# A change to a kernel

A Trainium2 kernel in raw Bass. Each change is traced through the code before it is run; then its result is given, and at the end why.

## The inputs

From the reference program:

~~~python
kernel_name = 'mk_seq_postln_d1_jaxref_r8_8c2ba1'
~~~

The reference program's inputs, by name, type and shape:

~~~text
L0_attn_tokens: float32 [8, 512, 128]
L0_attn_norm_w: float32 [128]
L0_attn_Wq: float32 [128, 1024]
L0_attn_Wkv: float32 [128, 2048]
L0_attn_Wo: float32 [1024, 128]
L0_attn_q_gamma: float32 [16, 64]
L0_attn_k_gamma: float32 [16, 64]
L0_ffn_rms_w: float32 [128]
L0_ffn_gate_w: float32 [8, 128]
L0_ffn_W1: float32 [8, 128, 512]
L0_ffn_b1: float32 [8, 512]
L0_ffn_W2: float32 [8, 512, 128]
L0_ffn_b2: float32 [8, 128]
~~~

## The kernel

This version passes the check below. Parts that the changes do not touch are left out, as marked.

~~~python
from contextlib import ExitStack
import concourse.bass as bass
import concourse.mybir as mybir
F32 = mybir.dt.float32
F32R = mybir.dt.float32r
I32 = mybir.dt.int32
ALU = mybir.AluOpType
ACT = mybir.ActivationFunctionType
AX_X = mybir.AxisListType.X
P = 128
D = 128
HEADS, DH = 16, 64
BATCHES, SEQ = 8, 512
TOKENS = BATCHES * SEQ
PAIRS = HEADS // 2
GROUPS = BATCHES * PAIRS
QT = SEQ // P
TILES = TOKENS // P
EXPERTS, FF = 8, 512
FK = FF // P
PART_TOKEN_TILES = (TILES - QT, QT)
PART_SLOT_TILES = tuple(t + EXPERTS - 1 for t in PART_TOKEN_TILES)
A_TILES, SLOT_TILES = PART_SLOT_TILES[0], sum(PART_SLOT_TILES)
PART_DRAM_TILES = tuple(EXPERTS * t + EXPERTS - 1 for t in PART_TOKEN_TILES)
DRAM_TILES = sum(PART_DRAM_TILES)
LEAD_TILES = 15
ROUND_TILES = 9
LOOP_ROUNDS = (A_TILES - LEAD_TILES) // ROUND_TILES
REST_TILES = range(LEAD_TILES + LOOP_ROUNDS * ROUND_TILES, SLOT_TILES)
ZERO_TILES = 32
ZEROS_STORED = 16 * -(-DRAM_TILES // ZERO_TILES)
CLAMP = 50.0
EPS_ATTN = 1.1920928955078125e-07
EPS_FFN = 1e-6
EPS_LN = 1e-5
TINY = 1e-24
NORM_CHUNKS = [range(0, 4 * QT), range(4 * QT, 7 * QT), range(7 * QT, 8 * QT)]
RSQRT_MAGIC = float(0x5F3759DF)
class Steps:
    def __init__(self, engine, sem):
        self.engine, self.sem, self.n = engine, sem, 0
    def restart(self):
        self.engine.sem_clear(self.sem)
        self.n = 0
    def after(self, instruction):
        instruction.then_inc(self.sem, 1)
        self.n += 1
        self.engine.wait_ge(self.sem, self.n)
def build(nc, tokens, norm_w, wq, wkv, wo, q_gamma, k_gamma, rms_w, gate_w, w1, b1, w2, b2, out):
    sorted_x = nc.dram_tensor("sorted_x", [DRAM_TILES * P, D], F32, kind="Internal").ap()
    sorted_ys = [nc.dram_tensor(f"sorted_y{part}", [n * P, D], F32, kind="Internal").ap()
                 for part, n in enumerate(PART_SLOT_TILES)]
    with ExitStack() as ctx:
        def sb(name, shape, dt=F32):
            return ctx.enter_context(nc.sbuf_tensor(name, shape, dt))
        def sem(name):
            return ctx.enter_context(nc.semaphore(name))
        w_hi = sb("w_hi", [P, PAIRS, 3 * P], F32R)
        w_lo = sb("w_lo", [P, PAIRS, 3 * P], F32R)
        w_o = sb("w_o", [P, PAIRS, D])
        w_1 = sb("w_1", [P, EXPERTS, FF])
        w_2 = sb("w_2", [P, EXPERTS, FK * D])
        b_1 = sb("b_1", [P, EXPERTS, FF])
        b_2 = sb("b_2", [P, EXPERTS, D])
        gate_t = sb("gate_t", [P, EXPERTS])
# ... lines 66 to 70 left out
        ones = sb("ones", [P, P])
        before = sb("before", [P, P])
        count_i = sb("count_i", [P, 64], I32)
        count = sb("count", [P, 64])
# ... lines 75 to 115 left out
        slot_f = sb("slot_f", [P, QT])
        batch_slot = sb("batch_slot", [P, QT], I32)
        next_slot = sb("next_slot", [P, EXPERTS])
        slot = sb("slot", [P, TILES], I32)
        score = sb("score", [P, TILES])
        row_f = sb("row_f", [P, TILES])
        row = sb("row", [P, TILES], I32)
        n_tiles = sb("n_tiles", [P, EXPERTS])
        ends = sb("ends", [P, EXPERTS])
        owner_f = sb("owner_f", [P, A_TILES])
        owner = sb("owner", [P, SLOT_TILES], I32)
        place_f = sb("place_f", [P, A_TILES])
        place = sb("place", [P, SLOT_TILES], I32)
        sq_flat = sq[:].rearrange("p a b -> p (a b)")
        ra, rb = sq_flat[:, 0:TILES * EXPERTS], sq_flat[:, TILES * EXPERTS:2 * TILES * EXPERTS]
        cmp_n, cmp_s = sq_flat[:, 0:A_TILES * EXPERTS], sq_flat[:, 2 * TILES * EXPERTS:(2 * TILES + A_TILES) * EXPERTS]
        w_f = pr[:, 1, :, :].rearrange("p a b -> p (a b)")[:, 0:PAIRS * 3 * P].rearrange("p (c n) -> p c n", c=PAIRS)
        p0 = pr[:, 0, :, :].rearrange("p a b -> p (a b)")
        p1 = pr[:, 1, :, :].rearrange("p a b -> p (a b)")
        pre = [p0[:, m * FF:(m + 1) * FF] for m in range(3)]
        hid = [p0[:, (3 + m) * FF:(4 + m) * FF] for m in range(3)]
        xs = [p0[:, 6 * FF + m * P:6 * FF + (m + 1) * P] for m in range(3)]
        xst = [p0[:, 6 * FF + (3 + m) * P:6 * FF + (4 + m) * P] for m in range(3)]
        th = [p1[:, m * FF:(m + 1) * FF] for m in range(3)]
        ht_sb = p1[:, 3 * FF:4 * FF]
        ys = [p1[:, 4 * FF + m * P:4 * FF + (m + 1) * P] for m in range(3)]
        yr = at[:].rearrange("p c n -> p (c n)").rearrange("p (t d) -> p t d", d=D)
        ps = ctx.enter_context(nc.psum_tensor("ps", [P, 8, 512], F32))
        S = [ps[:, 2 * k:2 * k + 2, :] for k in range(2)]
        AV, DEN, XA, XB = ps[:, 4, :], ps[:, 5, :], ps[:, 6, :], ps[:, 7, :]
        U = [ps[:, m, :] for m in range(3)]
        HT, Y, XST = ps[:, 3, :], ps[:, 4, 0:D], ps[:, 6, 0:P]
        x0_loaded, x_loaded = sem("x0_loaded"), sem("x_loaded")
        w_first_loaded, w_loaded, cols_loaded = sem("w_first_loaded"), sem("w_loaded"), sem("cols_loaded")
        wo_loaded, ffn_loaded = sem("wo_loaded"), sem("ffn_loaded")
        w_first_split, w_split = sem("w_first_split"), sem("w_split")
        zeroed = sem("zeroed")
        zeros_stored = sem("zeros_stored")
        made, consts_ready, scale_ready = sem("made"), sem("consts_ready"), sem("scale_ready")
        dve_steps, pool_steps = sem("dve_steps"), sem("pool_steps")
        xh_ready, xt_transposed = sem("xh_ready"), sem("xt_transposed")
        xt_hi_ready, xt_ready = sem("xt_hi_ready"), sem("xt_ready")
        qk_projected = sem("qk_projected")
        squared, qk_scaled = sem("squared"), sem("qk_scaled")
        squares_summed = sem("squares_summed")
        v_projected, v_copied = sem("v_projected"), sem("v_copied")
        q_transposed, qt_hi_ready, qt_ready = sem("q_transposed"), sem("qt_hi_ready"), sem("qt_ready")
        k_transposed, kt_hi_ready, kt_ready = sem("k_transposed"), sem("kt_hi_ready"), sem("kt_ready")
        scored, tanh_done, exp_done = sem("scored"), sem("tanh_done"), sem("exp_done")
        pv_done, sums_ready, den_done, at_ready = sem("pv_done"), sem("sums_ready"), sem("den_done"), sem("at_ready")
        wo_done, x1_ready = sem("wo_done"), sem("x1_ready")
        xq_ready, xq_transposed, xrt_ready = sem("xq_ready"), sem("xq_transposed"), sem("xrt_ready")
        logits_done, logits_copied = sem("logits_done"), sem("logits_copied")
        hot_ready, ranked, ranks_copied = sem("hot_ready"), sem("ranked"), sem("ranks_copied")
        slots_ready = sem("slots_ready")
        next_slot_ready, xq_free = sem("next_slot_ready"), sem("xq_free")
        scattered = sem("scattered")
        rows_known, owners_ready = sem("rows_known"), sem("owners_ready")
        shifted_ready, score_exp_done = sem("shifted_ready"), sem("score_exp_done")
        xs_loaded = [sem(f"xs_loaded{m}") for m in range(3)]
        y_stored = [sem(f"y_stored{m}") for m in range(3)]
        xs_transposed, xst_ready, up_done = sem("xs_transposed"), sem("xst_ready"), sem("up_done")
        pre_ready, th_ready, hid_ready = sem("pre_ready"), sem("th_ready"), sem("hid_ready")
        h_transposed, ht_copied, down_done, y_ready = sem("h_transposed"), sem("ht_copied"), sem("down_done"), sem("y_ready")
        gathered = [sem(f"gathered{n}") for n in range(TILES // QT)]
        norm_ready = sem("norm_ready")
        out_ready, out_stored = sem("out_ready"), sem("out_stored")
        block = ctx.enter_context(nc.Block())
        LEAD = 4
        ROUNDS = BATCHES - 1
        def total(i, k, each, plus):
            n = each * k + plus
            return n if i is None else i * (each * PAIRS) + n
        def batch(i, k, plus=0):
            n = k // PAIRS + plus
            return n if i is None else i + n
        def experts(engine, s, n):
            _, values = nc.values_load_multi_w_load_instructions(
                owner[0:1, bass.ds(s, n)], engines=[engine], min_val=0, max_val=EXPERTS - 1)
            return values
        @block.sync
        def _(sp):
            xv = tokens.rearrange("(t p) d -> p t d", p=P)
            sp.dma_start(x[:, 0:QT, :], xv[:, 0:QT, :]).then_inc(x0_loaded, 16)
            for n, w in enumerate((wq, wkv[:, 0:HEADS * DH], wkv[:, HEADS * DH:2 * HEADS * DH])):
                sp.dma_start(w_f[:, 0, n * P:(n + 1) * P], w[:, 0:P]).then_inc(w_first_loaded, 16)
# ... lines 202 to 219 left out
            sp.wait_ge(zeros_stored, ZEROS_STORED)
            sp.dma_start(b_1[:].rearrange("p e f -> p (e f)"), b1.to_broadcast([P, EXPERTS * FF])).then_inc(ffn_loaded, 16)
            sp.dma_start(b_2[:].rearrange("p e f -> p (e f)"), b2.to_broadcast([P, EXPERTS * D])).then_inc(ffn_loaded, 16)
            def load(s, m):
                t = sp.value_load(place[0:1, bass.ds(s, 1)], min_val=0, max_val=DRAM_TILES - 1)
                sp.dma_start(xs[m % 3], sorted_x[bass.ds(t * P, P), :]).then_inc(xs_loaded[m % 3], 16)
# ... lines 226 to 229 left out
            for m in range(3):
                load(m, m)
            with sp.Fori(1, A_TILES // 3) as i:
                for m in range(3):
                    sp.wait_ge(xs_transposed, i * 3 + m - 2)
                    load(i * 3 + m, m)
            for s in range(A_TILES - A_TILES % 3, A_TILES):
                sp.wait_ge(xs_transposed, s - 2)
                load(s, s)
            sp.wait_ge(owners_ready, 2)
            sp.wait_ge(scattered, 16 * TILES)
            for s in range(A_TILES, SLOT_TILES):
                sp.wait_ge(xs_transposed, s - 2)
                load(s, s)
# ... lines 244 to 248 left out
            sp.wait_ge(out_stored, 16 * len(NORM_CHUNKS))
        @block.gpsimd
        def _(pool):
            steps = Steps(pool, pool_steps)
            nc.gpsimd.memset(ident[:], 0.0).then_inc(made, 1)
            nc.gpsimd.memset(ones[:], 1.0).then_inc(made, 1)
            nc.gpsimd.iota(count_i[:], pattern=[[1, 64]], base=0, channel_multiplier=0).then_inc(made, 1)
            pool.wait_ge(made, 3)
            nc.gpsimd.affine_select(out=ident[:], in_=ident[:], compare_op=ALU.not_equal, fill=1.0, base=0,
                                    pattern=[[-1, P]], channel_multiplier=1).then_inc(consts_ready, 1)
            nc.gpsimd.affine_select(out=before[:], in_=ones[:], compare_op=ALU.is_gt, fill=0.0, base=0,
                                    pattern=[[1, P]], channel_multiplier=-1).then_inc(consts_ready, 1)
            nc.gpsimd.memset(zeros, 0.0).then_inc(zeroed, 1)
            def body(i, k, first=False):
                pair = pr[:, k % 2, :, :]
                pool.wait_ge(exp_done, total(i, k, 2, 1))
                steps.after(nc.gpsimd.tensor_tensor(pair_sums[:, 0, :], pair[:, 0, :], pair[:, 1, :], ALU.add))
                pool.wait_ge(exp_done, total(i, k, 2, 2))
                steps.after(nc.gpsimd.tensor_tensor(pair_sums[:, 1, :], pair[:, 2, :], pair[:, 3, :], ALU.add))
                if not first:
                    pool.wait_ge(den_done, total(i, k, 1, 0))
                nc.gpsimd.tensor_tensor(sums[:], pair_sums[:, 0, :], pair_sums[:, 1, :], ALU.add).then_inc(sums_ready, 1)
                if k % PAIRS == 3 and k > PAIRS:
                    scatter(batch(i, k))
                pool.wait_ge(sums_ready, total(i, k, 1, 1))
            def scatter(n):
                pool.wait_ge(slots_ready, n)
                nc.gpsimd.tensor_tensor(next_slot[:], next_slot[:], incl[:, :, QT - 1], ALU.add).then_inc(next_slot_ready, 1)
                pool.wait_ge(zeros_stored, ZEROS_STORED)
                for t in range(QT):
                    nc.gpsimd.indirect_dma_start(
                        out=sorted_x, out_offset=bass.IndirectOffsetOnAxis(ap=batch_slot[:, t:t + 1], axis=0),
                        in_=xq[:, t, :], in_offset=None).then_inc(scattered, 16)
                pool.wait_ge(scattered, n * (16 * QT))
                pool.sem_inc(xq_free, 1)
            pool.wait_ge(w_split, 2)
            nc.gpsimd.tensor_tensor(w_lo[:, 1:PAIRS, :], w_f[:, 1:PAIRS, :], w_hi[:, 1:PAIRS, :].bitcast(F32),
                                    ALU.subtract).then_inc(w_split, 1)
            for k in range(LEAD):
                body(None, k, first=k == 0)
            with pool.Fori(0, ROUNDS) as i:
                steps.restart()
                for k in range(LEAD, LEAD + PAIRS):
                    body(i, k)
            steps.restart()
            for k in range(GROUPS - LEAD, GROUPS):
                body(None, k)
            scatter(BATCHES)
            first = 0
            for part in range(2):
                stored = A_TILES if part == 0 else SLOT_TILES
                for m in range(3):
                    pool.wait_ge(y_stored[m], 16 * len(range(m, stored, 3)))
                pool.wait_ge(rows_known, part + 1)
                for t in range(first, first + PART_TOKEN_TILES[part]):
                    nc.gpsimd.indirect_dma_start(
                        out=yr[:, t, :], out_offset=None, in_=sorted_ys[part],
                        in_offset=bass.IndirectOffsetOnAxis(ap=row[:, t:t + 1], axis=0)).then_inc(gathered[t // QT], 16)
                first += PART_TOKEN_TILES[part]
        @block.scalar
        def _(act):
            def squares(i, k, first=False):
                act.wait_ge(qk_projected, total(i, k, 1, 1))
                if not first:
                    act.wait_ge(squares_summed, total(i, k, 1, 0))
                nc.scalar.activation(sq[:].rearrange("p a b -> p (a b)"),
                                     ps[:, 6:8, :].rearrange("p a b -> p (a b)"), ACT.Square).then_inc(squared, 1)
            def copy_v(g, half, copies):
                act.wait_ge(v_projected, copies)
                nc.scalar.activation(v[:, g % 4:g % 4 + 2, 2 * half:2 * half + 2, :].rearrange("p g t d -> p t g d"),
                                     DEN.rearrange("p (t g d) -> p t g d", t=2, g=2), ACT.Copy).then_inc(v_copied, 1)
            def tanh(i, k, j):
                act.wait_ge(scored, total(i, k, 4, j + 1))
                nc.scalar.activation(pr[:, k % 2, j, :], S[j % 2].rearrange("p a b -> p (a b)"), ACT.Tanh,
                                     scale=1.0 / CLAMP).then_inc(tanh_done, 1)
            def exps(i, k, half):
                act.wait_ge(tanh_done, total(i, k, 4, 2 * half + 2))
                w = pr[:, k % 2, 2 * half:2 * half + 2, :].rearrange("p a b -> p (a b)")
                nc.scalar.activation(w, w, ACT.Exp, scale=CLAMP / DH ** 0.5).then_inc(exp_done, 1)
            def high(dst, src, scale, done):
                nc.scalar.activation(dst, src, ACT.Copy, scale=scale).then_inc(done, 1)
            def high_q(i, k):
                act.wait_ge(q_transposed, total(i, k, 1, 1))
                high(qt_hi[:, k % 2, :], XB, scale_qk[:, 0, k % PAIRS:k % PAIRS + 1], qt_hi_ready)
            def high_k(i, k):
                act.wait_ge(k_transposed, total(i, k, 1, 1))
                high(kt_hi[:, k % 2, :], XA, scale_qk[:, 1, k % PAIRS:k % PAIRS + 1], kt_hi_ready)
            def high_xt(n):
                act.wait_ge(xt_transposed, n)
                high(xt_hi[:], DEN, norm_col[:, 0:1], xt_hi_ready)
            def router_steps(c, n):
                if c == 1:
                    act.wait_ge(xq_transposed, n)
                    high(xrt[:], DEN, rms_col[:, 0:1], xrt_ready)
                if c == 2:
                    act.wait_ge(logits_done, n)
                    high(batch_logits[:].rearrange("p a b -> p (a b)"), DEN[:, 0:QT * EXPERTS], 1.0, logits_copied)
                if c == 3:
                    act.wait_ge(ranked, n)
                    high(ranks[:].rearrange("p a e t -> p (a e t)"), DEN[:, 0:2 * QT * EXPERTS], 1.0, ranks_copied)
            def body(i, k, first=False, prepare=True, score_next=True):
                c, done = k % PAIRS, k >= PAIRS
                if score_next:
                    if not first:
                        act.wait_ge(pv_done, total(i, k, 1, 0))
                        act.wait_ge(sums_ready, total(i, k, 1, 0))
                    tanh(i, k + 1, 0)
                if prepare:
                    squares(i, k + 2)
                if score_next:
                    tanh(i, k + 1, 1)
                if done and c in (2, 3):
                    router_steps(c, batch(i, k))
                if score_next:
                    exps(i, k + 1, 0)
                    tanh(i, k + 1, 2)
                if prepare:
                    copy_v(k + 2 - k % 2, k % 2, total(i, k, 1, 3))
                    high_q(i, k + 2)
                    high_k(i, k + 2)
                if score_next:
                    tanh(i, k + 1, 3)
                if done and c == 1:
                    router_steps(c, batch(i, k))
                if c == 5 and k < GROUPS - LEAD:
                    high_xt(batch(i, k, 2))
                if score_next:
                    exps(i, k + 1, 1)
            act.wait_ge(made, 2)
            nc.scalar.activation(warm[:], ones[:, 0:1], ACT.Tanh)
            act.wait_ge(w_first_loaded, 48)
            high(w_hi[:, 0, :], w_f[:, 0, :], 1.0, w_split)
# ... lines 381 to 384 left out
            act.wait_ge(scale_ready, 1)
            squares(None, 0, first=True)
            high_q(None, 0)
            high_k(None, 0)
            squares(None, 1)
            tanh(None, 0, 0)
            tanh(None, 0, 1)
            high_q(None, 1)
            high_k(None, 1)
            copy_v(0, 0, 1)
            exps(None, 0, 0)
            tanh(None, 0, 2)
            copy_v(0, 1, 2)
            tanh(None, 0, 3)
            exps(None, 0, 1)
            act.wait_ge(w_split, 3)
            for k in range(LEAD):
                body(None, k, first=k == 0)
            with act.Fori(0, ROUNDS) as i:
                for k in range(LEAD, LEAD + PAIRS):
                    body(i, k)
            for k in range(GROUPS - LEAD, GROUPS):
                body(None, k, prepare=k + 2 < GROUPS, score_next=k + 1 < GROUPS)
            def move_xst(s, m):
                act.wait_ge(xs_transposed, s + 1)
                high(xst[m % 3], XST, rms_col[:, 0:1], xst_ready)
            def tanh_pre(s, m):
                act.wait_ge(pre_ready, s + 1)
                nc.scalar.activation(th[m % 3], pre[m % 3], ACT.Tanh, scale=0.5).then_inc(th_ready, 1)
            def store(s, m, part):
                act.wait_ge(y_ready, s + 1)
                act.dma_start(sorted_ys[part][bass.ds((s - part * A_TILES) * P, P), :], ys[m % 3]).then_inc(y_stored[m % 3], 16)
            def tile(s, m, first=False, ahead2=True, ahead3=True, part=0):
                act.wait_ge(h_transposed, s + 1)
                if not first:
                    act.wait_ge(down_done, s)
                nc.scalar.activation(ht_sb, HT, ACT.Copy, scale=0.5).then_inc(ht_copied, 1)
                if ahead3:
                    move_xst(s + 3, m + 3)
                if ahead2:
                    tanh_pre(s + 2, m + 2)
                if not first:
                    store(s - 1, m + 2, part)
            for s in range(3):
                move_xst(s, s)
            act.wait_ge(pv_done, GROUPS)
            act.wait_ge(sums_ready, GROUPS)
            tanh_pre(0, 0)
            tanh_pre(1, 1)
            for s in range(LEAD_TILES):
                tile(s, s, first=s == 0)
                if s in (8, 9, 12):
                    router_steps({8: 1, 9: 2, 12: 3}[s], BATCHES)
                if s == 12:
                    act.wait_ge(shifted_ready, 1)
                    nc.scalar.activation(rb, ra, ACT.Exp).then_inc(score_exp_done, 1)
            with act.Fori(0, LOOP_ROUNDS) as i:
                for k in range(ROUND_TILES):
                    tile(i * ROUND_TILES + (LEAD_TILES + k), k)
            for s in REST_TILES:
                tile(s, s, ahead2=s + 2 < SLOT_TILES, ahead3=s + 3 < SLOT_TILES, part=int(s > A_TILES))
            store(SLOT_TILES - 1, SLOT_TILES - 1, 1)
            for n, tiles in enumerate(NORM_CHUNKS):
                act.wait_ge(norm_ready, n + 1)
                for t in tiles:
                    last = nc.scalar.activation(yr[:, t, :], yr[:, t, :], ACT.Identity, bias=ss[:, t:t + 1],
                                                scale=rs[:, t:t + 1])
                last.then_inc(out_ready, 1)
        @block.vector
        def _(dve):
            V = nc.vector
            steps = Steps(dve, dve_steps)
            def rsqrt(cols):
                y, s, a, b = rs[:, cols], ss[:, cols], na[:, cols], nb[:, cols]
                steps.after(V.tensor_scalar(y.bitcast(I32), s.bitcast(I32), -0.5, RSQRT_MAGIC, ALU.mult, ALU.add))
                steps.after(V.tensor_tensor(a, y, s, ALU.mult))
                steps.after(V.tensor_tensor(b, a, y, ALU.mult))
                steps.after(V.scalar_tensor_tensor(a, b, -10.0 / 3.0, b, ALU.add, ALU.mult))
                steps.after(V.scalar_tensor_tensor(y, a, 5.0, y, ALU.add, ALU.mult))
                steps.after(V.scalar_tensor_tensor(a, y, -0.5 * 0.375 ** 3, s, ALU.mult, ALU.mult))
                steps.after(V.tensor_tensor(b, a, y, ALU.mult))
                steps.after(V.scalar_tensor_tensor(y, b, 1.5 * 0.375, y, ALU.add, ALU.mult))
            HEAD_COLS = slice(0, 16)
            ROW_COLS = slice(16, 16 + QT)
            def rows_squares(rows, eps):
                tmp = den_t[:].rearrange("p (a b) -> p a b", b=D)
                steps.after(V.tensor_tensor(tmp, rows, rows, ALU.mult))
                steps.after(V.tensor_reduce(ss[:, ROW_COLS], tmp, AX_X, ALU.add))
                steps.after(V.tensor_scalar(ss[:, ROW_COLS], ss[:, ROW_COLS], 1.0 / D, eps, ALU.mult, ALU.add))
            def centre(rows):
                steps.after(V.tensor_reduce(ss[:, ROW_COLS], rows, AX_X, ALU.add))
                steps.after(V.tensor_scalar(ss[:, ROW_COLS], ss[:, ROW_COLS], 1.0 / D, None, ALU.mult))
                steps.after(V.tensor_tensor(rows, rows, ss[:, ROW_COLS].unsqueeze(2).to_broadcast([P, QT, D]), ALU.subtract))
            def scale_heads(i, k, first=False):
                dve.wait_ge(squared, total(i, k, 1, 1))
                V.tensor_reduce(ss[:, HEAD_COLS], sq[:].rearrange("p a (h d) -> p (a h) d", d=DH), AX_X,
# ... lines 481 to 483 left out
                rsqrt(HEAD_COLS)
                if not first:
                    dve.wait_ge(k_transposed, total(i, k, 1, 0))
                for half, bank in enumerate((XA, XB)):
                    V.tensor_tensor(qk[:, 2 * half:2 * half + 2, :].rearrange("p a (h d) -> p (a h) d", d=DH),
                                    bank.rearrange("p (a d) -> p a d", d=DH),
                                    rs[:, 8 * half:8 * half + 8].unsqueeze(2).to_broadcast([P, 8, DH]),
                                    ALU.mult).then_inc(qk_scaled, 1)
            def low(dst, src, scale, hi, done):
                V.scalar_tensor_tensor(dst, src, scale, hi.bitcast(F32), ALU.mult, ALU.subtract).then_inc(done, 1)
            def low_q(i, k):
                dve.wait_ge(qt_hi_ready, total(i, k, 1, 1))
                low(qt_lo[:, k % 2, :], XB, scale_qk[:, 0, k % PAIRS:k % PAIRS + 1], qt_hi[:, k % 2, :], qt_ready)
            def low_k(i, k):
                dve.wait_ge(kt_hi_ready, total(i, k, 1, 1))
                low(kt_lo[:, k % 2, :], XA, scale_qk[:, 1, k % PAIRS:k % PAIRS + 1], kt_hi[:, k % 2, :], kt_ready)
            def low_xt(n):
                dve.wait_ge(xt_hi_ready, n)
                low(xt_lo[:], DEN, norm_col[:, 0:1], xt_hi[:], xt_ready)
            def normalise(i, k):
                dve.wait_ge(den_done, total(i, k, 1, 1))
                steps.after(V.transpose(den_t[:], DEN))
                steps.after(V.reciprocal(den_r[:], den_t[:].rearrange("p (a b) -> p a b", b=32)[:, :, 0]))
                steps.after(V.transpose(den_t[:].rearrange("p (a b) -> p a b", b=32),
                                        den_r[:].unsqueeze(2).to_broadcast([P, SEQ // 32, 32])))
                V.tensor_tensor(at[:, k % PAIRS, :], AV, den_t[:], ALU.mult).then_inc(at_ready, 1)
                dve.wait_ge(at_ready, total(i, k, 1, 1))
            def x_squares(b):
                rows_squares(x[:, bass.ds(b * QT, QT), :], EPS_ATTN)
            def x_hat(b):
                rows = x[:, bass.ds(b * QT, QT), :]
                rsqrt(ROW_COLS)
                V.tensor_tensor(xh[:], rows, rs[:, ROW_COLS].unsqueeze(2).to_broadcast([P, QT, D]),
                                ALU.mult).then_inc(xh_ready, 1)
            def residual(b, n, transposed):
                dve.wait_ge(xt_transposed, transposed)
                dve.wait_ge(wo_done, n)
                V.tensor_tensor(xh[:].rearrange("p a b -> p (a b)"),
                                x[:, bass.ds(b * QT, QT), :].rearrange("p a b -> p (a b)"), DEN,
                                ALU.add).then_inc(x1_ready, 1)
            def layer_norm_1(b):
                steps.after(V.tensor_tensor(x[:, bass.ds(b * QT, QT), :], xh[:],
                                            rs[:, ROW_COLS].unsqueeze(2).to_broadcast([P, QT, D]), ALU.mult))
            def router_squares(b):
                rows_squares(x[:, bass.ds(b * QT, QT), :], EPS_FFN)
            def router_rows(b, n):
                dve.wait_ge(xq_free, n)
                rows = x[:, bass.ds(b * QT, QT), :]
                V.tensor_tensor(xq[:], rows, rs[:, ROW_COLS].unsqueeze(2).to_broadcast([P, QT, D]),
                                ALU.mult).then_inc(xq_ready, 1)
# ... lines 534 to 547 left out
            def assign(b, n):
# ... lines 549 to 559 left out
                V.tensor_copy(batch_slot[:], slot_f[:]).then_inc(slots_ready, 1)
            def body(i, k, prepare=True):
                c, done = k % PAIRS, k >= PAIRS
                n = batch(i, k)
                ahead = k < GROUPS - LEAD
                if c == 1 and done:
                    router_squares(batch(i, k, -1))
                if c == 4 and ahead:
                    x_squares(batch(i, k, 1))
                if prepare:
                    scale_heads(i, k + 2)
                if c == 0 and done:
                    residual(batch(i, k, -1), n, batch(i, k, 1))
                    dve.wait_ge(x1_ready, n)
                    centre(xh[:])
                    rows_squares(xh[:], EPS_LN)
                    rsqrt(ROW_COLS)
                    layer_norm_1(batch(i, k, -1))
                if c == 1 and done:
                    rsqrt(ROW_COLS)
                    router_rows(batch(i, k, -1), n)
                if c == 2 and done:
                    choose(batch(i, k, -1), n)
                if c == 3 and done:
                    assign(batch(i, k, -1), n)
                if c == 4 and ahead:
                    x_hat(batch(i, k, 1))
                if prepare:
                    low_q(i, k + 2)
                    low_k(i, k + 2)
                if c == 5 and ahead:
                    low_xt(batch(i, k, 2))
                normalise(i, k)
# ... lines 593 to 611 left out
            dve.sem_inc(xq_free, 1)
            scale_heads(None, 0, first=True)
            low_q(None, 0)
            low_k(None, 0)
# ... lines 616 to 619 left out
            for k in range(LEAD):
                body(None, k)
            with dve.Fori(0, ROUNDS) as i:
                steps.restart()
                for k in range(LEAD, LEAD + PAIRS):
                    body(i, k)
            steps.restart()
            def slot_tiles(part):
                per_expert, n_slot = PART_TOKEN_TILES[part], PART_SLOT_TILES[part]
                s0 = part * A_TILES
                base = part * PART_DRAM_TILES[0]
                firsts, numbers = first_slots[:, part, :], count[:, 0:n_slot]
# ... lines 632 to 655 left out
            def token_rows(part):
                per_expert, t0 = PART_TOKEN_TILES[part], part * PART_TOKEN_TILES[0]
                base = part * PART_DRAM_TILES[0]
                firsts = first_slots[:, part, :]
                tokens_ = slice(t0, t0 + per_expert)
                te7 = lambda a: a[:, 0:per_expert * (EXPERTS - 1)].rearrange("p (t e) -> p t e", e=EXPERTS - 1)
                by_token = [P, per_expert, EXPERTS - 1]
                steps.after(V.tensor_tensor(te7(ra), slot[:, tokens_].unsqueeze(2).to_broadcast(by_token),
                                            firsts[:, 1:EXPERTS].unsqueeze(1).to_broadcast(by_token), ALU.is_ge))
                steps.after(V.tensor_tensor(te7(rb), te7(ra), n_tiles[:, 0:EXPERTS - 1].unsqueeze(1).to_broadcast(by_token),
                                            ALU.mult))
                steps.after(V.tensor_reduce(row_f[:, tokens_], te7(rb), AX_X, ALU.add))
                steps.after(V.tensor_scalar(row_f[:, tokens_], row_f[:, tokens_], -float(P), -float(base * P),
                                            ALU.mult, ALU.add))
                V.tensor_tensor(row[:, tokens_], row_f[:, tokens_], slot[:, tokens_], ALU.add).then_inc(rows_known, 1)
                dve.wait_ge(rows_known, part + 1)
            for k in range(GROUPS - LEAD, GROUPS):
                body(None, k, prepare=k + 2 < GROUPS)
                if k == GROUPS - 3:
                    slot_tiles(0)
                    token_rows(0)
            dve.wait_ge(ffn_loaded, 64)
            DVE = mybir.EngineType.DVE
            def hidden_pre(s, m, e):
                dve.wait_ge(up_done, s + 1)
                V.tensor_tensor(pre[m % 3], U[m % 3], b_1[:, bass.ds(e, 1), :].rearrange("p a b -> p (a b)"),
                                ALU.add).then_inc(pre_ready, 1)
            def hidden(s, m):
                dve.wait_ge(th_ready, s + 1)
                V.scalar_tensor_tensor(hid[m % 3], th[m % 3], 1.0, pre[m % 3], ALU.add, ALU.mult).then_inc(hid_ready, 1)
            def tile_out(s, m, e, stored=None):
                dve.wait_ge(down_done, s + 1)
                if stored is not None:
                    dve.wait_ge(y_stored[m % 3], stored)
                V.tensor_tensor(ys[m % 3], Y, b_2[:, bass.ds(e, 1), :].rearrange("p a b -> p (a b)"),
                                ALU.add).then_inc(y_ready, 1)
            def tile(s, k, known, stored=None, before=True, ahead1=True, ahead2=True, ahead3=True):
                if before:
                    tile_out(s - 1, k + 2, known[k - 1], stored)
                if ahead1:
                    hidden(s + 1, k + 1)
                if ahead3:
                    known[k + 3], = experts(DVE, s + 3, 1)
                if ahead2:
                    hidden_pre(s + 2, k + 2, known[k + 2])
            def router_softmax():
                te = lambda a: a.rearrange("p (t e) -> p t e", e=EXPERTS)
                V.tensor_tensor(te(ra), logits[:], top[:].unsqueeze(2).to_broadcast([P, TILES, EXPERTS]),
                                ALU.subtract).then_inc(shifted_ready, 1)
            def top_score():
                dve.wait_ge(score_exp_done, 1)
                steps.after(V.tensor_reduce(score[:], rb.rearrange("p (t e) -> p t e", e=EXPERTS), AX_X, ALU.add))
                steps.after(V.reciprocal(score[:], score[:]))
            def row_stats(b):
                tiles = range(b * QT, (b + 1) * QT)
                dve.wait_ge(gathered[b], 16 * QT)
                for t in tiles:
                    last = V.scalar_tensor_tensor(yr[:, t, :], yr[:, t, :], score[:, t:t + 1], x[:, t, :], ALU.mult, ALU.add)
                steps.after(last)
                for t in tiles:
                    last = V.bn_stats(stats[:, t - tiles.start, :], yr[:, t, :])
                steps.after(last)
                for t in tiles:
                    last = V.bn_aggr(mv[:, t, :], stats[:, t - tiles.start, :])
                steps.after(last)
            known = dict(enumerate(experts(DVE, 0, 3)))
            hidden_pre(0, 0, known[0])
            hidden(0, 0)
            hidden_pre(1, 1, known[1])
            last = BATCHES - 1
            residual(last, BATCHES, BATCHES)
            dve.wait_ge(x1_ready, BATCHES)
            for s in range(LEAD_TILES):
                if s == 1:
                    centre(xh[:])
                if s == 2:
                    rows_squares(xh[:], EPS_LN)
                if s in (3, 6):
                    rsqrt(ROW_COLS)
                if s == 4:
                    layer_norm_1(last)
                if s == 5:
                    router_squares(last)
                if s == 7:
                    router_rows(last, BATCHES)
                if s == 11:
                    choose(last, BATCHES)
                if s == 12:
                    router_softmax()
                if s == 13:
                    top_score()
                if s == 14:
                    assign(last, BATCHES)
                    slot_tiles(1)
                tile(s, s, known, stored=16 * ((s - 1) // 3) if s >= 4 else None, before=s >= 1)
            with dve.Fori(0, LOOP_ROUNDS) as i:
                s0 = i * ROUND_TILES + LEAD_TILES
                known = dict(zip(range(-1, 3), experts(DVE, s0 - 1, 4)))
                for k in range(ROUND_TILES):
                    tile(s0 + k, k, known, stored=i * (16 * ROUND_TILES // 3) + 16 * ((LEAD_TILES + k - 1) // 3),
                         ahead3=k + 1 < ROUND_TILES)
            s0 = REST_TILES.start
            known = dict(zip(range(s0 - 1, s0 + 3), experts(DVE, s0 - 1, 4)))
            early = {39: 0, 41: 1, 43: 2, 45: 3}
            for s in REST_TILES:
                if s == A_TILES + 1:
                    token_rows(1)
                tile(s, s, known, stored=16 * ((s - 1) // 3), ahead1=s + 1 < SLOT_TILES, ahead2=s + 2 < SLOT_TILES,
                     ahead3=s + 3 < SLOT_TILES)
                if s in early:
                    row_stats(early[s])
            tile_out(SLOT_TILES - 1, SLOT_TILES - 1, known[SLOT_TILES - 1], stored=16 * ((SLOT_TILES - 1) // 3))
            for n, tiles in enumerate(NORM_CHUNKS):
                w = slice(tiles.start, tiles.stop)
                for b in range(tiles.start // QT, tiles.stop // QT):
                    if b not in early.values():
                        row_stats(b)
                steps.after(V.tensor_scalar(ss[:, w], mv[:, w, 1], 1.0, EPS_LN, ALU.mult, ALU.add))
                rsqrt(w)
                V.scalar_tensor_tensor(ss[:, w], mv[:, w, 0], -1.0, rs[:, w], ALU.mult, ALU.mult).then_inc(norm_ready, 1)
                dve.wait_ge(norm_ready, n + 1)
        @block.tensor
        def _(pe):
            mm = nc.tensor.matmul
            def split_mm(out_, lhs_hi, lhs_lo, rhs_hi, rhs_lo):
                mm(out_, lhs_lo, rhs_hi, start=True, stop=False)
                mm(out_, lhs_hi, rhs_lo, start=False, stop=False)
                return mm(out_, lhs_hi, rhs_hi, start=False, stop=True)
            def project_qk(i, k, b, first=False):
                pe.wait_ge(xt_ready, b)
                if not first:
                    pe.wait_ge(kt_ready, total(i, k, 1, 0))
                    pe.wait_ge(qt_ready, total(i, k, 1, 0))
# ... lines 789 to 794 left out
            def project_v(k, half):
                c = k % PAIRS
                for t in (0, 1):
                    rows = slice((2 * half + t) * P, (2 * half + t + 1) * P)
                    last = split_mm(DEN[:, t * 2 * P:(t + 1) * 2 * P], xt_hi[:, rows], xt_lo[:, rows],
                                    w_hi[:, c:c + 2, 2 * P:3 * P], w_lo[:, c:c + 2, 2 * P:3 * P])
                last.then_inc(v_projected, 1)
            def transpose_qk(i, k):
                pe.wait_ge(qk_scaled, total(i, k, 2, 2))
                for bank, cols, done in ((XB, slice(0, P), q_transposed), (XA, slice(P, 2 * P), k_transposed)):
                    for t in range(QT):
                        last = nc.tensor.transpose(bank[:, t * P:(t + 1) * P], qk[:, t, cols], ident[:])
                    last.then_inc(done, 1)
            def scores(i, k, j, fresh=False):
                if j == 0:
                    pe.wait_ge(qt_ready, total(i, k, 1, 1))
                    pe.wait_ge(kt_ready, total(i, k, 1, 1))
                if not fresh:
                    pe.wait_ge(tanh_done, total(i, k, 4, j - 1))
                for n, (keys_, queries) in enumerate(((kt_lo, qt_hi), (kt_hi, qt_lo), (kt_hi, qt_hi))):
# ... lines 815 to 818 left out
                last.then_inc(scored, 1)
            def pv(i, k, j, first=False):
                if j % 2 == 0:
                    pe.wait_ge(exp_done, total(i, k, 2, j // 2 + 1))
# ... lines 823 to 832 left out
            def softmax_sums(i, k):
                pe.wait_ge(sums_ready, total(i, k, 1, 1))
                for h in range(2):
                    last = mm(DEN[DH * h:DH * (h + 1), :], ones[:, 0:DH], sums[:, h * SEQ:(h + 1) * SEQ],
                              start=True, stop=True)
                last.then_inc(den_done, 1)
            def output_projection(n):
                for t in range(QT):
                    for c in range(PAIRS):
                        last = mm(DEN[:, t * D:(t + 1) * D], at[:, c, t * P:(t + 1) * P], w_o[:, c, :],
                                  start=c == 0, stop=c == PAIRS - 1)
                last.then_inc(wo_done, 1)
            def transpose_rows(rows, done):
                for t in range(QT):
                    last = nc.tensor.transpose(DEN[:, t * P:(t + 1) * P], rows[:, t, :], ident[:])
                last.then_inc(done, 1)
            def router_logits(n):
                pe.wait_ge(xrt_ready, n)
                for t in range(QT):
                    last = mm(DEN[:, t * EXPERTS:(t + 1) * EXPERTS], xrt[:, t * P:(t + 1) * P], gate_t[:],
                              start=True, stop=True)
                last.then_inc(logits_done, 1)
            def rank_tokens(n):
                pe.wait_ge(hot_ready, n)
                w, hots = QT * EXPERTS, hot[:].rearrange("p e t -> p (e t)")
                mm(DEN[:, 0:w], before[:], hots, start=True, stop=True)
                mm(DEN[:, w:2 * w], ones[:], hots, start=True, stop=True).then_inc(ranked, 1)
            def body(i, k, first=False):
                c, done = k % PAIRS, k >= PAIRS
                prepare, score_next = k + 2 < GROUPS, k + 1 < GROUPS
                n = batch(i, k)
                if score_next:
                    scores(i, k + 1, 0)
                if prepare:
                    project_qk(i, k + 2, batch(i, k + 2, 1))
                if score_next:
                    scores(i, k + 1, 1)
                pv(i, k, 0, first)
                if c == 0 and done:
                    output_projection(n)
                if c == 2 and done:
                    router_logits(n)
                if c == 3 and done:
                    rank_tokens(n)
                pv(i, k, 1)
                if score_next:
                    scores(i, k + 1, 2)
                pv(i, k, 2)
                if done and c in (0, 2, 3):
                    pe.wait_ge({0: x1_ready, 2: logits_copied, 3: ranks_copied}[c], n)
                if prepare:
                    project_v(k + 2 - k % 2, k % 2)
                    transpose_qk(i, k + 2)
                if score_next:
                    scores(i, k + 1, 3)
                if prepare:
                    pe.wait_ge(v_copied, total(i, k, 1, 3))
                if c == 1 and done:
                    pe.wait_ge(xq_ready, n)
                    transpose_rows(xq, xq_transposed)
                if c == 5 and k < GROUPS - LEAD:
                    pe.wait_ge(xh_ready, batch(i, k, 2))
                    transpose_rows(xh, xt_transposed)
                pv(i, k, 3)
                if c == 1 and done:
                    pe.wait_ge(xrt_ready, n)
                if c == 5 and k < GROUPS - LEAD:
                    pe.wait_ge(xt_ready, batch(i, k, 2))
                softmax_sums(i, k)
# ... lines 902 to 904 left out
            pe.wait_ge(w_first_split, 1)
            project_qk(None, 0, 1, first=True)
            transpose_qk(None, 0)
            pe.wait_ge(w_split, 3)
            project_qk(None, 1, 1)
            scores(None, 0, 0, fresh=True)
            scores(None, 0, 1, fresh=True)
            transpose_qk(None, 1)
            project_v(0, 0)
# ... lines 914 to 918 left out
            for k in range(LEAD):
                body(None, k, first=k == 0)
            with pe.Fori(0, ROUNDS) as i:
                for k in range(LEAD, LEAD + PAIRS):
                    body(i, k)
            for k in range(GROUPS - LEAD, GROUPS):
                body(None, k)
            PE = mybir.EngineType.PE
            def transpose_x(m, loaded):
                pe.wait_ge(xs_loaded[m % 3], loaded)
                nc.tensor.transpose(XST, xs[m % 3], ident[:]).then_inc(xs_transposed, 1)
            def up(s, m, e, fresh=False):
                pe.wait_ge(xst_ready, s + 1)
                if not fresh:
                    pe.wait_ge(pre_ready, s - 2)
                mm(U[m % 3], xst[m % 3], w_1[:, bass.ds(e, 1), :].rearrange("p a b -> p (a b)"),
                   start=True, stop=True).then_inc(up_done, 1)
            def tile(s, k, known, loaded=None, first=False, ahead2=True, ahead3=True):
                m = k % 3
                pe.wait_ge(hid_ready, s + 1)
                if not first:
                    pe.wait_ge(ht_copied, s)
                for f in range(FK):
                    last = nc.tensor.transpose(HT[:, f * P:(f + 1) * P], hid[m][:, f * P:(f + 1) * P], ident[:])
                last.then_inc(h_transposed, 1)
                if ahead2:
                    up(s + 2, m + 2, known[k + 2], fresh=first)
                if loaded is not None:
                    pe.wait_ge(xst_ready, s + 3)
                    transpose_x(m + 3, loaded)
                if ahead3:
                    known[k + 3], = experts(PE, s + 3, 1)
                pe.wait_ge(ht_copied, s + 1)
                if not first:
                    pe.wait_ge(y_ready, s)
                for f in range(FK):
                    last = mm(Y, ht_sb[:, f * P:(f + 1) * P],
                              w_2[:, bass.ds(known[k], 1), f * D:(f + 1) * D].rearrange("p a b -> p (a b)"),
                              start=f == 0, stop=f == FK - 1)
                last.then_inc(down_done, 1)
            pe.wait_ge(owners_ready, 1)
            pe.wait_ge(ffn_loaded, 64)
            for s in range(3):
                if s:
                    pe.wait_ge(xst_ready, s)
                transpose_x(s, 16)
            known = dict(enumerate(experts(PE, 0, 3)))
            up(0, 0, known[0], fresh=True)
            up(1, 1, known[1], fresh=True)
            pe.wait_ge(at_ready, GROUPS)
            output_projection(BATCHES)
            for s in range(LEAD_TILES):
                if s == 8:
                    pe.wait_ge(xq_ready, BATCHES)
# ... lines 973 to 975 left out
                if s == 12:
                    rank_tokens(BATCHES)
                tile(s, s, known, loaded=16 * (s // 3) + 32, first=s == 0)
            with pe.Fori(0, LOOP_ROUNDS) as i:
                s0 = i * ROUND_TILES + LEAD_TILES
                known = dict(enumerate(experts(PE, s0, 3)))
                for k in range(ROUND_TILES):
                    tile(s0 + k, k, known, loaded=i * (16 * ROUND_TILES // 3) + (16 * ((LEAD_TILES + k) // 3) + 32),
                         ahead3=k + 1 < ROUND_TILES)
            s0 = REST_TILES.start
            known = dict(zip(range(s0, s0 + 3), experts(PE, s0, 3)))
            for s in REST_TILES:
                ahead = s + 3 < SLOT_TILES
                tile(s, s, known, loaded=16 * (s // 3) + 32 if ahead else None, ahead2=s + 2 < SLOT_TILES, ahead3=ahead)
_ORDER = ["tokens", "norm_w", "wq", "wkv", "wo", "q_gamma", "k_gamma", "rms_w", "gate_w", "w1", "b1", "w2", "b2"]
def kernel(L0_attn_tokens, L0_attn_norm_w, L0_attn_Wq, L0_attn_Wkv, L0_attn_Wo, L0_attn_q_gamma,
           L0_attn_k_gamma, L0_ffn_rms_w, L0_ffn_gate_w, L0_ffn_W1, L0_ffn_b1, L0_ffn_W2, L0_ffn_b2):
    import numpy as np
    import concourse.bacc as bacc
    from concourse.bass_utils import run_bass_kernel_spmd
    def column(a):
        return np.ascontiguousarray(np.asarray(a).reshape(-1, P).T)
# ... lines 998 to 1004 left out
    )
    nc = bacc.Bacc("TRN2", target_bir_lowering=False, num_devices=1)
    args = [nc.dram_tensor(f"in_{n}", arrays[n].shape, F32, kind="ExternalInput").ap() for n in _ORDER]
    out = nc.dram_tensor("out", [TOKENS, D], F32, kind="ExternalOutput").ap()
# ... lines 1009 to 1012 left out
~~~

## The check

Each version is built for the chip and then run in the instruction-level simulator with its race detector on. The run must end, and the outputs must be finite and agree with the reference within bounds. A version can fail by a data race, a semaphore race, a deadlock, NaN or inf, wrong values, a read of memory that it has not written, or a refusal by the build. The simulator fills memory that was never written with NaN and refuses most reads of bytes that still belong to an earlier tile.

## Change 1, to the kernel above

~~~diff
--- before.py
+++ after.py
@@ -136,7 +136,7 @@
         hid = [p0[:, (3 + m) * FF:(4 + m) * FF] for m in range(3)]
         xs = [p0[:, 6 * FF + m * P:6 * FF + (m + 1) * P] for m in range(3)]
         xst = [p0[:, 6 * FF + (3 + m) * P:6 * FF + (4 + m) * P] for m in range(3)]
-        th = [p1[:, m * FF:(m + 1) * FF] for m in range(3)]
+        sig = [p1[:, m * FF:(m + 1) * FF] for m in range(3)]
         ht_sb = p1[:, 3 * FF:4 * FF]
         ys = [p1[:, 4 * FF + m * P:4 * FF + (m + 1) * P] for m in range(3)]
         yr = at[:].rearrange("p c n -> p (c n)").rearrange("p (t d) -> p t d", d=D)
@@ -175,7 +175,7 @@
         xs_loaded = [sem(f"xs_loaded{m}") for m in range(3)]
         y_stored = [sem(f"y_stored{m}") for m in range(3)]
         xs_transposed, xst_ready, up_done = sem("xs_transposed"), sem("xst_ready"), sem("up_done")
-        pre_ready, th_ready, hid_ready = sem("pre_ready"), sem("th_ready"), sem("hid_ready")
+        pre_ready, sig_ready, hid_ready = sem("pre_ready"), sem("sig_ready"), sem("hid_ready")
         h_transposed, ht_copied, down_done, y_ready = sem("h_transposed"), sem("ht_copied"), sem("down_done"), sem("y_ready")
         gathered = [sem(f"gathered{n}") for n in range(TILES // QT)]
         norm_ready = sem("norm_ready")
@@ -293,7 +293,19 @@
             steps.restart()
             for k in range(GROUPS - LEAD, GROUPS):
                 body(None, k)
+            def hidden(s, m, fresh=False):
+                pool.wait_ge(sig_ready, s + 1)
+                if not fresh:
+                    pool.wait_ge(h_transposed, s - 2)
+                nc.gpsimd.tensor_tensor(hid[m % 3], sig[m % 3], pre[m % 3], ALU.mult).then_inc(hid_ready, 1)
+            for s in range(LEAD_TILES):
+                hidden(s, s, fresh=s < 3)
             scatter(BATCHES)
+            with pool.Fori(0, LOOP_ROUNDS) as i:
+                for k in range(ROUND_TILES):
+                    hidden(i * ROUND_TILES + (LEAD_TILES + k), k)
+            for s in range(REST_TILES.start, A_TILES):
+                hidden(s, s)
             first = 0
             for part in range(2):
                 stored = A_TILES if part == 0 else SLOT_TILES
@@ -408,9 +420,9 @@
             def move_xst(s, m):
                 act.wait_ge(xs_transposed, s + 1)
                 high(xst[m % 3], XST, rms_col[:, 0:1], xst_ready)
-            def tanh_pre(s, m):
+            def sigmoid_pre(s, m):
                 act.wait_ge(pre_ready, s + 1)
-                nc.scalar.activation(th[m % 3], pre[m % 3], ACT.Tanh, scale=0.5).then_inc(th_ready, 1)
+                nc.scalar.activation(sig[m % 3], pre[m % 3], ACT.Sigmoid).then_inc(sig_ready, 1)
             def store(s, m, part):
                 act.wait_ge(y_ready, s + 1)
                 act.dma_start(sorted_ys[part][bass.ds((s - part * A_TILES) * P, P), :], ys[m % 3]).then_inc(y_stored[m % 3], 16)
@@ -418,19 +430,19 @@
                 act.wait_ge(h_transposed, s + 1)
                 if not first:
                     act.wait_ge(down_done, s)
-                nc.scalar.activation(ht_sb, HT, ACT.Copy, scale=0.5).then_inc(ht_copied, 1)
+                nc.scalar.activation(ht_sb, HT, ACT.Copy).then_inc(ht_copied, 1)
                 if ahead3:
                     move_xst(s + 3, m + 3)
                 if ahead2:
-                    tanh_pre(s + 2, m + 2)
+                    sigmoid_pre(s + 2, m + 2)
                 if not first:
                     store(s - 1, m + 2, part)
             for s in range(3):
                 move_xst(s, s)
             act.wait_ge(pv_done, GROUPS)
             act.wait_ge(sums_ready, GROUPS)
-            tanh_pre(0, 0)
-            tanh_pre(1, 1)
+            sigmoid_pre(0, 0)
+            sigmoid_pre(1, 1)
             for s in range(LEAD_TILES):
                 tile(s, s, first=s == 0)
                 if s in (8, 9, 12):
@@ -676,28 +688,30 @@
                     token_rows(0)
             dve.wait_ge(ffn_loaded, 64)
             DVE = mybir.EngineType.DVE
-            def hidden_pre(s, m, e):
+            def hidden_pre(s, m, e, fresh=False):
                 dve.wait_ge(up_done, s + 1)
+                if not fresh:
+                    dve.wait_ge(hid_ready, s - 2)
                 V.tensor_tensor(pre[m % 3], U[m % 3], b_1[:, bass.ds(e, 1), :].rearrange("p a b -> p (a b)"),
                                 ALU.add).then_inc(pre_ready, 1)
             def hidden(s, m):
-                dve.wait_ge(th_ready, s + 1)
-                V.scalar_tensor_tensor(hid[m % 3], th[m % 3], 1.0, pre[m % 3], ALU.add, ALU.mult).then_inc(hid_ready, 1)
+                dve.wait_ge(sig_ready, s + 1)
+                V.tensor_tensor(hid[m % 3], sig[m % 3], pre[m % 3], ALU.mult).then_inc(hid_ready, 1)
             def tile_out(s, m, e, stored=None):
                 dve.wait_ge(down_done, s + 1)
                 if stored is not None:
                     dve.wait_ge(y_stored[m % 3], stored)
                 V.tensor_tensor(ys[m % 3], Y, b_2[:, bass.ds(e, 1), :].rearrange("p a b -> p (a b)"),
                                 ALU.add).then_inc(y_ready, 1)
-            def tile(s, k, known, stored=None, before=True, ahead1=True, ahead2=True, ahead3=True):
+            def tile(s, k, known, stored=None, before=True, own_hidden=False, ahead2=True, ahead3=True):
                 if before:
                     tile_out(s - 1, k + 2, known[k - 1], stored)
-                if ahead1:
+                if own_hidden:
                     hidden(s + 1, k + 1)
                 if ahead3:
                     known[k + 3], = experts(DVE, s + 3, 1)
                 if ahead2:
-                    hidden_pre(s + 2, k + 2, known[k + 2])
+                    hidden_pre(s + 2, k + 2, known[k + 2], fresh=not before)
             def router_softmax():
                 te = lambda a: a.rearrange("p (t e) -> p t e", e=EXPERTS)
                 V.tensor_tensor(te(ra), logits[:], top[:].unsqueeze(2).to_broadcast([P, TILES, EXPERTS]),
@@ -719,9 +733,8 @@
                     last = V.bn_aggr(mv[:, t, :], stats[:, t - tiles.start, :])
                 steps.after(last)
             known = dict(enumerate(experts(DVE, 0, 3)))
-            hidden_pre(0, 0, known[0])
-            hidden(0, 0)
-            hidden_pre(1, 1, known[1])
+            hidden_pre(0, 0, known[0], fresh=True)
+            hidden_pre(1, 1, known[1], fresh=True)
             last = BATCHES - 1
             residual(last, BATCHES, BATCHES)
             dve.wait_ge(x1_ready, BATCHES)
@@ -758,9 +771,11 @@
             known = dict(zip(range(s0 - 1, s0 + 3), experts(DVE, s0 - 1, 4)))
             early = {39: 0, 41: 1, 43: 2, 45: 3}
             for s in REST_TILES:
+                if s == A_TILES - 1:
+                    dve.wait_ge(hid_ready, A_TILES)
                 if s == A_TILES + 1:
                     token_rows(1)
-                tile(s, s, known, stored=16 * ((s - 1) // 3), ahead1=s + 1 < SLOT_TILES, ahead2=s + 2 < SLOT_TILES,
+                tile(s, s, known, stored=16 * ((s - 1) // 3), own_hidden=A_TILES <= s + 1 < SLOT_TILES, ahead2=s + 2 < SLOT_TILES,
                      ahead3=s + 3 < SLOT_TILES)
                 if s in early:
                     row_stats(early[s])
~~~

### Trace

1. The hunks in order.
   - `th` becomes `sig`: same columns of `p1`, m*512 to (m+1)*512.
   - `th_ready` becomes `sig_ready`; the semaphore count is unchanged.
   - Pool gains `hidden`, writing `hid[m % 3]` from `sig` and `pre`, for tiles 0..14 before `scatter(BATCHES)`, in a new loop after it, and for `range(REST_TILES.start, A_TILES)`.
   - Act: `sigmoid_pre` replaces `tanh_pre`, and the HT copy loses `scale=0.5`.
   - DVE: `hidden_pre` gains a wait on `hid_ready`, `hidden` becomes a plain product, and `tile` takes `own_hidden`, default False.
   - The DVE prologue loses `hidden(0, 0)`.
   - The DVE rest loop gains a wait for `hid_ready` at A_TILES, and `own_hidden` for late tiles.

2. Constants. TILES=32, QT=4, so the parts hold 28 and 4 token tiles and 35 and 11 slot tiles. A_TILES=35, SLOT_TILES=46, LOOP_ROUNDS=(35-15)//9=2, REST_TILES=33..45. Pool makes hidden 0..14, then 15+9i+k for i=0,1 (15..32), then 33 and 34: 35 tiles. DVE makes `hidden(s+1)` for 35 <= s+1 < 46, tiles 35..45: 11 more. The total is 46, each once.

3. Values. Before, the product was (tanh(pre/2)+1)*pre, halved in the HT copy. Since sigmoid(p) = (tanh(p/2)+1)/2, `sig*pre` with an unscaled copy is the same quantity. Both makers of `hid` use the plain product, so no tile keeps a stray factor of 2. The Trainium skill's page on ScalarE lists Sigmoid as a table function and says the back end places the table load each activation needs; the switch to Exp at s=12 costs time only.

4. Operand legality. `hid`, `sig` and `pre` are slices of `pr`, an SBUF tensor that Pool already reads and writes in its `body`. All are [P, 512] fp32. PSUM stays with DVE, which reads U in `hidden_pre`. Index: in the Pool loop m=k and s=15+9i+k, with 15 and 9 multiples of 3, so s%3 = k%3.

5. Does Pool read `pre` and `sig` after they are written? `pool.wait_ge(sig_ready, s + 1)`: act increments it on the activation, itself behind `act.wait_ge(pre_ready, s + 1)`. Both writes are complete. For s=0 the chain is DVE `hidden_pre(0)`, act `sigmoid_pre(0)`, Pool. The p0/p1 bytes last held softmax pairs; act waits `pv_done` and `sums_ready` at GROUPS before its first sigmoid, so Pool's first `hid` write also follows the PE's reads of those pairs.

6. WAR on `hid`. Pool `hidden(3)` overwrites hid[0] behind `h_transposed >= 1`, the increment on tile 0's last transpose. Middle, s=20: waits 18, so tile 17 has been transposed. Last, s=34: waits 32, tile 31. The wait counts match the three-slot ring. For DVE's tile 35, the old reader is tile 32's transpose; `tile_out(33)` waits `down_done >= 34` earlier in the same tile, later than that transpose.

7. WAR on `pre`, with the removed DVE order. DVE formerly read `pre` itself in `hidden`. Now `hidden_pre(3)` in tile 1 waits `hid_ready >= 1`, Pool's read of pre[0]; that Pool instruction also followed act's read of pre[0]. `hidden_pre(2)` is in tile 0, where `before` is False, so `fresh=True`: pre[2] has no earlier FFN user. Prologue tiles 0 and 1 are likewise first uses. In the loop at i=0, k=0, `hidden_pre(17)` waits 15, hidden(14).

8. WAR on `sig`. Act `sigmoid_pre(s+2)` overwrites the slot that `hidden(s-1)` reads. It waits `pre_ready >= s+3`, given by `hidden_pre(s+2)`, which waited `hid_ready >= s`, meaning hidden(s-1) finished. Ordered transitively; at s=1, sigmoid_pre(3) follows hidden(0).

9. Can two engines' increments of `hid_ready` mix? Before DVE's first own hidden, `if s == A_TILES - 1: dve.wait_ge(hid_ready, A_TILES)` runs at s=34, and `own_hidden` first holds at s=34 (tile 35), just after it. All 35 Pool increments are in, and Pool makes none later. The PE's wait for 36 needs DVE's increment; waits up to 35 can be met by Pool alone. The counts do not mix.

10. Is that wait at 34 a deadlock? Pool hidden(34) needs `sig_ready` 35: act tile 32, which first does `move_xst(35)` behind `xs_transposed` 36. PE tile 32 transposes x 35, loaded by SP after `owners_ready` 2 and `scattered` 512. Owners come from `slot_tiles(1)` at DVE s=14, and the scatters from Pool before tile 15. Pre 34 is DVE tile 32 and pre 35 is tile 33, both ahead of the wait. No edge runs back to DVE tile 34.

11. Is the delayed `scatter(BATCHES)` a cycle? It now follows hidden(14), which needs `sig_ready` 15 from act tile 12, hence `pre_ready` 15 from DVE tile 12, and `hid_ready` 12. Act's router copy and Exp at s=12 come after act tile 12, while DVE waits for Exp in `top_score` at s=13, after its tile 12. So hidden(14) never needs DVE s=14. `assign` and `slot_tiles` are partly left out; even if they wait there for `next_slot_ready` at 8, Pool reaches the scatter once `slots_ready` is given. `scatter` then waits only for zeros and its own DMAs. `router_rows` at s=7 waits `xq_free` 8: one initial increment and scatters 1..7, unaffected.

12. Steady state and tail. PE tile s waits `hid_ready` s+1, Pool waits `h_transposed` s-2, and DVE `hidden_pre(s+2)` waits `hid_ready` s, already implied by `tile_out(s-1)`'s `down_done` s. All edges lead to older tiles or earlier stages. In the tail, `hidden_pre(45)` at s=43 waits 43; by then DVE's hidden(44) has been issued and hidden(42) was already needed for `down_done` 43. Pool's gathers follow hidden(34); those of part 0 need stores 0..34 and `rows_known` 1, and DVE waits for gathered rows first at s=39, after tile_out(34) at s=35 and `token_rows(1)` at s=36.

13. Weighing. No fault appears. The riskiest new access is Pool's read of `pre` against DVE's rewrite, closed by `dve.wait_ge(hid_ready, s - 2)`; the handover of `hid_ready` is closed by the wait for A_TILES. The remaining risk lies in unprinted lines of `assign` and `slot_tiles`. The forecast is a pass.

Verdict before the run: it passes the check (chance of passing: 90 in 100).

### Result

The version passed the check.

## Why change 1 passed

A near version deadlocked:

~~~text
DeadlockException: Deadlock detected!
simulate(): machine quiescent with 18 timeline(s) still parked — deadlock:
  core 0 I-1546: parked on SemWait { wait: SyncWait { sync_type: semaphore, id: 166, ant_name: Some("pre_ready"), wait_mode: sem_ge_imm, wait_value: Some(17), wait_reg: None }, receive_overhead_ns: 8 }
  core 0 I-3229: parked on SemWait { wait: SyncWait { sync_type: semaphore, id: 150, ant_name: Some("next_slot_ready"), wait_mode: sem_ge_imm, wait_value: Some(9), wait_reg: None }, receive_overhead_ns: 7 }
[cut]
~~~

From that version to this one:

~~~diff
--- before.py
+++ after.py
@@ -299,10 +299,12 @@
                     pool.wait_ge(h_transposed, s - 2)
                 nc.gpsimd.tensor_tensor(hid[m % 3], sig[m % 3], pre[m % 3], ALU.mult).then_inc(hid_ready, 1)
-            for s in range(LEAD_TILES + 2):
+            for s in range(LEAD_TILES):
                 hidden(s, s, fresh=s < 3)
             scatter(BATCHES)
             with pool.Fori(0, LOOP_ROUNDS) as i:
                 for k in range(ROUND_TILES):
-                    hidden(i * ROUND_TILES + (LEAD_TILES + 2 + k), LEAD_TILES + 2 + k)
+                    hidden(i * ROUND_TILES + (LEAD_TILES + k), k)
+            for s in range(REST_TILES.start, A_TILES):
+                hidden(s, s)
             first = 0
             for part in range(2):
~~~

The place most likely to break is where Pool's in-order stream turns from `hidden` to `scatter(BATCHES)`. The printed order `for s in range(LEAD_TILES):` keeps it right. Its last tile is 14. `hidden(14)` needs `sig_ready` 15 from act's tile 12, hence `pre_ready` 15 from `hidden_pre(14)` in DVE tile 12, ahead of `assign(last, BATCHES)` and `slot_tiles(1)` at s=14.

The near version ran `range(LEAD_TILES + 2)`, so Pool also owed `hidden(16)` before the scatter. That needs `sig_ready` 17, and act's `sigmoid_pre(16)` waits for `pre_ready` 17, the wait of I-1546. The 17th increment is `hidden_pre(16)` in DVE tile 14, behind `assign` and `slot_tiles(1)`. I-3229, parked on `next_slot_ready` 9, is likely DVE in one of those two partly unprinted functions. The missing increment comes from `scatter`, which stands behind Pool's `hidden(16)`. So Pool waits for act, act for DVE, and DVE for Pool.

The rule comes from the code and the message: work placed ahead of a signal in one engine's stream must not need what the waiter for that signal issues afterwards. `hidden(15)` alone would not close the cycle, by the code: its `pre` is made in DVE tile 13. That variant was not run.

On a chip. No chip run of this version is shown, and a pass in the simulator leaves that open.

The trace in hindsight. The forecast was right. Step 11 decided it: "hidden(14) never needs DVE s=14" is the fact that the near version violates with `hidden(16)`. One value there is off: "wait there for `next_slot_ready` at 8"; the near version's message shows a wait for 9, so likely an earlier increment outside the printed scatters adds one. The conclusion stands, since Pool's eighth scatter still gives the last increment. Step 4 also overstates: by the printed lines Pool's `body` only reads `pr`, through `pair`, and writes `pair_sums` and `sums`; the operands stay legal, since they lie in SBUF. The remaining counts recount correctly. Step 11 rested on left-out lines of `assign` and `slot_tiles`; the pass settles that doubt for the simulator. Step 13 names the `pre` rewrite as the riskiest access, while the run of the near version points at the scatter's place in Pool's stream.

To carry over. When work is moved into an engine's in-order stream ahead of a step that signals another engine, find the last moved item's producer and check that it is issued before, not after, the other engine's wait for that signal.
